# First raw-Bass version of the fused DLRM tower: embedding gathers, pairwise dot products and the three-layer top MLP, with looped engine programs and hand-written semaphores

A Trainium2 kernel in raw Bass, reviewed for correctness before it was run.

## The reference

~~~python
import numpy as np
import jax
import jax.numpy as jnp
def _softmax(x, axis=-1):
    return jax.nn.softmax(x, axis=axis)
def _gelu(x):
    return jax.nn.gelu(x, approximate=True)
def _silu(x):
    return jax.nn.silu(x)
def _sigmoid(x):
    return jax.nn.sigmoid(x)
def _layernorm(x, axis=-1, eps=1e-05):
    m = jnp.mean(x, axis=axis, keepdims=True)
    v = jnp.var(x, axis=axis, keepdims=True)
    return (x - m) / jnp.sqrt(v + eps)
def _scatter_add(tgt, idx, src, axis=0):
    return tgt.at[idx].add(src)
def _segment_sum(src, seg, n):
    return jax.ops.segment_sum(src, seg, n)
kernel_name = 'mk_dlrm_tower_d1_rec_r8_2349a2'
def setup_inputs(seed: int=0):
    np.random.seed(seed)
    _w = jnp.asarray
    def _rec_inputs():
        import jax
        import jax.numpy as jnp
        _tk = jax.random.key(seed)
        ids = jnp.stack([jax.random.randint(jax.random.fold_in(_tk, 200 + f), (512,), 0, v, jnp.int32) for f, v in enumerate([125000, 12500, 1250, 1250, 12500, 1000, 1000, 1000, 1250, 12500, 12500, 1250, 12500, 12500, 1250, 12500, 1000, 1250, 12500, 1000, 1250, 1250, 1250, 1250, 1000, 1250])], axis=1)
        tbl_0 = 0.05 * jax.random.normal(jax.random.fold_in(_tk, 500 + 0), (125000, 128), jnp.float32)
        tbl_1 = 0.05 * jax.random.normal(jax.random.fold_in(_tk, 500 + 1), (12500, 128), jnp.float32)
        tbl_2 = 0.05 * jax.random.normal(jax.random.fold_in(_tk, 500 + 2), (1250, 128), jnp.float32)
        tbl_3 = 0.05 * jax.random.normal(jax.random.fold_in(_tk, 500 + 3), (1250, 128), jnp.float32)
        tbl_4 = 0.05 * jax.random.normal(jax.random.fold_in(_tk, 500 + 4), (12500, 128), jnp.float32)
        tbl_5 = 0.05 * jax.random.normal(jax.random.fold_in(_tk, 500 + 5), (1000, 128), jnp.float32)
        tbl_6 = 0.05 * jax.random.normal(jax.random.fold_in(_tk, 500 + 6), (1000, 128), jnp.float32)
        tbl_7 = 0.05 * jax.random.normal(jax.random.fold_in(_tk, 500 + 7), (1000, 128), jnp.float32)
        tbl_8 = 0.05 * jax.random.normal(jax.random.fold_in(_tk, 500 + 8), (1250, 128), jnp.float32)
        tbl_9 = 0.05 * jax.random.normal(jax.random.fold_in(_tk, 500 + 9), (12500, 128), jnp.float32)
        tbl_10 = 0.05 * jax.random.normal(jax.random.fold_in(_tk, 500 + 10), (12500, 128), jnp.float32)
        tbl_11 = 0.05 * jax.random.normal(jax.random.fold_in(_tk, 500 + 11), (1250, 128), jnp.float32)
        tbl_12 = 0.05 * jax.random.normal(jax.random.fold_in(_tk, 500 + 12), (12500, 128), jnp.float32)
        tbl_13 = 0.05 * jax.random.normal(jax.random.fold_in(_tk, 500 + 13), (12500, 128), jnp.float32)
        tbl_14 = 0.05 * jax.random.normal(jax.random.fold_in(_tk, 500 + 14), (1250, 128), jnp.float32)
        tbl_15 = 0.05 * jax.random.normal(jax.random.fold_in(_tk, 500 + 15), (12500, 128), jnp.float32)
        tbl_16 = 0.05 * jax.random.normal(jax.random.fold_in(_tk, 500 + 16), (1000, 128), jnp.float32)
        tbl_17 = 0.05 * jax.random.normal(jax.random.fold_in(_tk, 500 + 17), (1250, 128), jnp.float32)
        tbl_18 = 0.05 * jax.random.normal(jax.random.fold_in(_tk, 500 + 18), (12500, 128), jnp.float32)
        tbl_19 = 0.05 * jax.random.normal(jax.random.fold_in(_tk, 500 + 19), (1000, 128), jnp.float32)
        tbl_20 = 0.05 * jax.random.normal(jax.random.fold_in(_tk, 500 + 20), (1250, 128), jnp.float32)
        tbl_21 = 0.05 * jax.random.normal(jax.random.fold_in(_tk, 500 + 21), (1250, 128), jnp.float32)
        tbl_22 = 0.05 * jax.random.normal(jax.random.fold_in(_tk, 500 + 22), (1250, 128), jnp.float32)
        tbl_23 = 0.05 * jax.random.normal(jax.random.fold_in(_tk, 500 + 23), (1250, 128), jnp.float32)
        tbl_24 = 0.05 * jax.random.normal(jax.random.fold_in(_tk, 500 + 24), (1000, 128), jnp.float32)
        tbl_25 = 0.05 * jax.random.normal(jax.random.fold_in(_tk, 500 + 25), (1250, 128), jnp.float32)
        _rk = jax.random.fold_in(_tk, 7)
        r_dense_features = -0.000520686 + 1.00062 * jax.random.normal(jax.random.fold_in(_rk, 101), (512, 128), jnp.float32)
        W_top1 = 0.0405887 * jax.random.normal(jax.random.fold_in(_tk, 801), (607, 512), jnp.float32)
        W_top2 = 0.0441942 * jax.random.normal(jax.random.fold_in(_tk, 802), (512, 256), jnp.float32)
        W_top3 = 0.0625 * jax.random.normal(jax.random.fold_in(_tk, 803), (256, 1), jnp.float32)
        b_top1 = jnp.zeros((512,), jnp.float32)
        b_top2 = jnp.zeros((256,), jnp.float32)
        return (r_dense_features, ids, tbl_0, tbl_1, tbl_2, tbl_3, tbl_4, tbl_5, tbl_6, tbl_7, tbl_8, tbl_9, tbl_10, tbl_11, tbl_12, tbl_13, tbl_14, tbl_15, tbl_16, tbl_17, tbl_18, tbl_19, tbl_20, tbl_21, tbl_22, tbl_23, tbl_24, tbl_25, W_top1, b_top1, W_top2, b_top2, W_top3)
    r_dense_features, ids, tbl_0, tbl_1, tbl_2, tbl_3, tbl_4, tbl_5, tbl_6, tbl_7, tbl_8, tbl_9, tbl_10, tbl_11, tbl_12, tbl_13, tbl_14, tbl_15, tbl_16, tbl_17, tbl_18, tbl_19, tbl_20, tbl_21, tbl_22, tbl_23, tbl_24, tbl_25, W_top1, b_top1, W_top2, b_top2, W_top3 = _rec_inputs()
    def _L0_rec_setup():
        import jax, jax.numpy as jnp
        import numpy as np
        B, F, D = (2048, 26, 128)
        key = jax.random.key(seed)
        k1, k2 = jax.random.split(key)
        dense_features = jax.random.normal(k1, (B, D), dtype=jnp.float32)
        sparse_values = jax.random.normal(k2, (B, F, D), dtype=jnp.float32)
        return {'dense_features': dense_features, 'sparse_values': sparse_values}
    _L0_rec_all = _L0_rec_setup()
    _L0_rec_in = {k: v for k, v in _L0_rec_all.items() if k in ()}
    del _L0_rec_all
    return {'r_dense_features': r_dense_features, 'ids': ids, 'tbl_0': tbl_0, 'tbl_1': tbl_1, 'tbl_2': tbl_2, 'tbl_3': tbl_3, 'tbl_4': tbl_4, 'tbl_5': tbl_5, 'tbl_6': tbl_6, 'tbl_7': tbl_7, 'tbl_8': tbl_8, 'tbl_9': tbl_9, 'tbl_10': tbl_10, 'tbl_11': tbl_11, 'tbl_12': tbl_12, 'tbl_13': tbl_13, 'tbl_14': tbl_14, 'tbl_15': tbl_15, 'tbl_16': tbl_16, 'tbl_17': tbl_17, 'tbl_18': tbl_18, 'tbl_19': tbl_19, 'tbl_20': tbl_20, 'tbl_21': tbl_21, 'tbl_22': tbl_22, 'tbl_23': tbl_23, 'tbl_24': tbl_24, 'tbl_25': tbl_25, 'W_top1': W_top1, 'b_top1': b_top1, 'W_top2': W_top2, 'b_top2': b_top2, 'W_top3': W_top3}
def reference(r_dense_features, ids, tbl_0, tbl_1, tbl_2, tbl_3, tbl_4, tbl_5, tbl_6, tbl_7, tbl_8, tbl_9, tbl_10, tbl_11, tbl_12, tbl_13, tbl_14, tbl_15, tbl_16, tbl_17, tbl_18, tbl_19, tbl_20, tbl_21, tbl_22, tbl_23, tbl_24, tbl_25, W_top1, b_top1, W_top2, b_top2, W_top3):
    import jax
    import jax.numpy as jnp
    def _L0_rec_ref(dense_features, sparse_values):
        import jax, jax.numpy as jnp
        import numpy as np
        B, F, D = (2048, 26, 128)
        sd = jnp.einsum('bfd,bd->bf', sparse_values, dense_features)
        ss = jnp.einsum('bfd,bgd->bfg', sparse_values, sparse_values)
        iu, ju = jnp.triu_indices(F, k=1)
        pairs = ss[:, iu, ju]
        return jnp.concatenate([dense_features, sd, pairs], axis=1)
    e = jnp.stack([tbl_0[ids[:, 0]], tbl_1[ids[:, 1]], tbl_2[ids[:, 2]], tbl_3[ids[:, 3]], tbl_4[ids[:, 4]], tbl_5[ids[:, 5]], tbl_6[ids[:, 6]], tbl_7[ids[:, 7]], tbl_8[ids[:, 8]], tbl_9[ids[:, 9]], tbl_10[ids[:, 10]], tbl_11[ids[:, 11]], tbl_12[ids[:, 12]], tbl_13[ids[:, 13]], tbl_14[ids[:, 14]], tbl_15[ids[:, 15]], tbl_16[ids[:, 16]], tbl_17[ids[:, 17]], tbl_18[ids[:, 18]], tbl_19[ids[:, 19]], tbl_20[ids[:, 20]], tbl_21[ids[:, 21]], tbl_22[ids[:, 22]], tbl_23[ids[:, 23]], tbl_24[ids[:, 24]], tbl_25[ids[:, 25]]], axis=1)
    z = _L0_rec_ref(r_dense_features, e)
    z = z.reshape(z.shape[0], -1)
    h = jnp.concatenate([z, r_dense_features], axis=1)
    h = jnp.maximum(h @ W_top1 + b_top1, 0.0)
    h = jnp.maximum(h @ W_top2 + b_top2, 0.0)
    y = h @ W_top3
    return y
_drawn_inputs = setup_inputs
def setup_inputs(seed=0):
    import zlib
    import numpy as np
    out = dict(_drawn_inputs(seed))
    spreads = {'b_top1': (0.0, 0.1), 'b_top2': (0.0, 0.1)}
    factors = {}
    for name, (base, spread) in spreads.items():
        noise = np.random.default_rng([zlib.crc32(name.encode()), seed]).standard_normal(out[name].shape)
        drawn = base * np.exp(spread * noise) if base else spread * noise
        out[name] = jnp.asarray(drawn.astype(out[name].dtype))
    for name, factor in factors.items():
        out[name] = (out[name] * factor).astype(out[name].dtype)
    return out
~~~

## The kernel

A first version; none has passed the check yet.

The kernel handles the 512 samples as four tiles of 128. It gathers 26 embedding rows per sample, transposes them on TensorE, and forms a 27-by-26 block of each sample's Gram matrix (the columns of the 26 fields) by multiplying four samples at a time and keeping the diagonal blocks. The two dense slices of `W_top1` are added into one weight. The pair weights are rearranged on the host, so the dot products can be contracted in seven accumulating steps. VectorE and ScalarE share the PSUM evacuation, each with its own banks or partition quadrants, and monotonic semaphores order all engines.

~~~python
from contextlib import ExitStack
import concourse.bass as bass
from concourse import mybir
F32 = mybir.dt.float32
I32 = mybir.dt.int32
ALU = mybir.AluOpType
ACT = mybir.ActivationFunctionType
P = 128
BATCH, D, FIELDS = 512, 128, 26
H1, H2 = 512, 256
TILES = BATCH // P
SLOTS = FIELDS + 1
PITCH = 32
QUADS = P // PITCH
GROUPS = P // QUADS
HALF = GROUPS // 2
BANK = 512
COLS = QUADS * FIELDS
PER_BANK = BANK // COLS
GRAM_BANKS = HALF // PER_BANK
STEPS = -(-FIELDS // QUADS)
BATCHES = [(g, min(4, FIELDS - g)) for g in range(0, FIELDS, 4)]
NB = len(BATCHES)
NB_DVE, NB_ACT = len(BATCHES[0::2]), len(BATCHES[1::2])
OC1, OC2 = H1 // P, H2 // P
def build(nc, ins, out):
    with ExitStack() as ctx:
        def sb(name, shape, dt=F32):
            return ctx.enter_context(nc.sbuf_tensor(name, shape, dt))
        def sem(name):
            return ctx.enter_context(nc.semaphore(name))
        ids = sb("ids_sb", [P, TILES, FIELDS], I32)
        dense = sb("dense", [P, TILES, D])
        ident = sb("ident", [P, P])
        rows = sb("rows", [P, FIELDS, D])
        dense_t = sb("dense_t", [P, BATCH])
        vecs = sb("vecs", [P, P, PITCH])
        dots = sb("dots", [P, STEPS, P])
        w1_dense = sb("w1_dense", [P, 2, H1])
        w1_fold = sb("w1_fold", [P, H1])
        w1_dots = sb("w1_dots", [P, STEPS, H1])
        w2 = sb("w2", [P, OC1, H2])
        w3 = sb("w3", [P, OC2])
        b1 = sb("b1", [P, OC1])
        b2 = sb("b2", [P, OC2])
        h1 = sb("h1", [P, OC1, P])
        h2 = sb("h2", [P, OC2, P])
        y = sb("y", [P, TILES])
        ps_dve = ctx.enter_context(nc.psum_tensor("ps_dve", [P, 4, P], F32))
        ps_act = ctx.enter_context(nc.psum_tensor("ps_act", [P, 4, P], F32))
        ps_gram = ctx.enter_context(nc.psum_tensor("ps_gram", [P, GRAM_BANKS, BANK], F32))
        ps_h_dve = ctx.enter_context(nc.psum_tensor("ps_h_dve", [P, BANK], F32))
        ps_h_act = ctx.enter_context(nc.psum_tensor("ps_h_act", [P, BANK], F32))
        s_ids = sem("s_ids")
        s_dense = sem("s_dense")
        s_w1 = sem("s_w1")
        s_w2 = sem("s_w2")
        s_zero = sem("s_zero")
        s_ident = sem("s_ident")
        s_pad = sem("s_pad")
        s_fold = sem("s_fold")
        s_rows = [sem(f"s_rows{g}") for g in range(NB)]
        s_dense_tp = sem("s_dense_tp")
        s_tp = sem("s_tp")
        s_dve_read = sem("s_dve_read")
        s_act_read = sem("s_act_read")
        s_slot0 = sem("s_slot0")
        s_gram = sem("s_gram")
        s_fold_dve = sem("s_fold_dve")
        s_fold_act = sem("s_fold_act")
        s_h1 = sem("s_h1")
        s_h2 = sem("s_h2")
        s_y = sem("s_y")
        s_h_dve_read = sem("s_h_dve_read")
        s_h_act_read = sem("s_h_act_read")
        s_out = sem("s_out")
        def gram_block(s, q):
            steps = len(range(q, FIELDS, QUADS))
            src = ps_gram[PITCH * s:PITCH * (s + 1), :, 0:PER_BANK * COLS].rearrange(
                "a k (g c) -> a k g c", g=PER_BANK)
            return src[:, :, :, s * FIELDS + q:(s + 1) * FIELDS:QUADS], steps
        def dots_block(s, q, half, steps):
            dst = dots[PITCH * q:PITCH * (q + 1), 0:steps, :].rearrange(
                "a j (h k g s) -> a h s k g j", h=2, k=GRAM_BANKS, g=PER_BANK)
            return dst[:, half, s]
        def vecs_block(g0, n):
            return vecs[:, :, 1 + g0:1 + g0 + n].rearrange("d p f -> d f p")
        block = ctx.enter_context(nc.Block())
        @block.sync
        def _(sp):
            sp.dma_start(ids[:, :, :], ins["ids"].rearrange("(p t) f -> p t f", t=TILES)).then_inc(s_ids, 16)
            sp.dma_start(dense[:, :, :], ins["r_dense_features"].rearrange("(p t) d -> p t d", t=TILES)
                         ).then_inc(s_dense, 16)
            sp.dma_start(w1_dense[:, :, :], ins["w1_dense"]).then_inc(s_w1, 16)
            sp.dma_start(w1_dots[:, :, :], ins["w1_dots"]).then_inc(s_w1, 16)
            sp.dma_start(b1[:, :], ins["b_top1"]).then_inc(s_w1, 16)
            sp.dma_start(w2[:, :, :], ins["W_top2"]).then_inc(s_w2, 16)
            sp.dma_start(b2[:, :], ins["b_top2"]).then_inc(s_w2, 16)
            sp.dma_start(w3[:, :], ins["W_top3"]).then_inc(s_w2, 16)
            sp.wait_ge(s_h_dve_read, TILES * 3)
            sp.dma_start(out.rearrange("(p t) o -> p (t o)", t=TILES), y[:, :]).then_inc(s_out, 16)
            sp.wait_ge(s_out, 16)
        @block.gpsimd
        def _(pool):
            nc.gpsimd.memset(ident[:, :], 0.0).then_inc(s_zero, 1)
            pool.wait_ge(s_zero, 1)
            nc.gpsimd.affine_select(out=ident[:, :], in_=ident[:, :], compare_op=ALU.not_equal, fill=1.0,
                                    base=0, pattern=[[-1, P]], channel_multiplier=1).then_inc(s_ident, 1)
            pool.wait_ge(s_ids, 16)
            for t in range(TILES):
                for g, (f0, n) in enumerate(BATCHES):
                    if t >= 1:
                        pool.wait_ge(s_tp, (t - 1) * NB + g + 1)
                    for f in range(f0, f0 + n):
                        pool.indirect_dma_start(
                            out=rows[:, f, :], out_offset=None, in_=ins[f"tbl_{f}"],
                            in_offset=bass.IndirectOffsetOnAxis(ap=ids[:, t, f:f + 1], axis=0),
                        ).then_inc(s_rows[g], 16)
        @block.tensor
        def _(pe):
            pe.wait_ge(s_ident, 1)
            pe.wait_ge(s_dense, 16)
            for t in range(TILES):
                last = pe.transpose(ps_dve[:, t, :], dense[:, t, :], ident[:, :])
            last.then_inc(s_dense_tp, 1)
            pe.wait_ge(s_w1, 48)
            pe.wait_ge(s_w2, 48)
            pe.wait_ge(s_fold, 1)
            pe.wait_ge(s_pad, 1)
            with pe.Fori(0, TILES) as t:
                for g, (f0, n) in enumerate(BATCHES):
                    pe.wait_ge(s_rows[g], t * (16 * n) + 16 * n)
                    if g % 2 == 0:
                        ps = ps_dve
                        pe.wait_ge(s_dve_read, t * (NB_DVE + 1) + (1 + g // 2))
                    else:
                        ps = ps_act
                        pe.wait_ge(s_act_read, t * (NB_ACT + 1) + g // 2)
                    for k in range(n):
                        last = pe.transpose(ps[:, k, :], rows[:, f0 + k, :], ident[:, :])
                    last.then_inc(s_tp, 1)
                pe.wait_ge(s_slot0, t + 1)
                pe.wait_ge(s_dve_read, t * (NB_DVE + 1) + (1 + NB_DVE))
                pe.wait_ge(s_act_read, t * (NB_ACT + 1) + NB_ACT)
                for half in range(2):
                    pe.wait_ge(s_fold_dve, t * 2 + half)
                    pe.wait_ge(s_fold_act, t * 2 + half)
                    for g in range(HALF):
                        p0 = QUADS * (half * HALF + g)
                        c0 = (g % PER_BANK) * COLS
                        last = pe.matmul(ps_gram[:, g // PER_BANK, c0:c0 + COLS],
                                         vecs[:, p0:p0 + QUADS, :], vecs[:, p0:p0 + QUADS, 1:SLOTS],
                                         start=True, stop=True)
                    last.then_inc(s_gram, 1)
                for o in range(OC1):
                    ps = ps_h_act if o % 2 else ps_h_dve
                    if o % 2:
                        pe.wait_ge(s_h_act_read, t * 2 + o // 2)
                    else:
                        pe.wait_ge(s_h_dve_read, t * 3 + o // 2)
                    pe.matmul(ps[:, 0:P], w1_fold[:, o * P:(o + 1) * P],
                              dense_t[:, bass.ds(t * P, P)], start=True, stop=False)
                    if o == 0:
                        pe.wait_ge(s_fold_dve, t * 2 + 2)
                        pe.wait_ge(s_fold_act, t * 2 + 2)
                    for j in range(STEPS):
                        k = PITCH * min(QUADS, FIELDS - QUADS * j)
                        last = pe.matmul(ps[:, 0:P], w1_dots[0:k, j, o * P:(o + 1) * P],
                                         dots[0:k, j, :], start=False, stop=(j == STEPS - 1))
                    last.then_inc(s_h1, 1)
                pe.wait_ge(s_h_dve_read, t * 3 + 2)
                pe.wait_ge(s_h_act_read, t * 2 + 2)
                for o in range(OC2):
                    ps = ps_act if o % 2 else ps_dve
                    for c in range(OC1):
                        last = pe.matmul(ps[:, 0, :], w2[:, c, o * P:(o + 1) * P], h1[:, c, :],
                                         start=(c == 0), stop=(c == OC1 - 1))
                    last.then_inc(s_h2, 1)
                pe.wait_ge(s_dve_read, t * (NB_DVE + 1) + (NB_DVE + 2))
                pe.wait_ge(s_act_read, t * (NB_ACT + 1) + (NB_ACT + 1))
                for c in range(OC2):
                    last = pe.matmul(ps_h_dve[:, 0:1], h2[:, c, :], w3[:, c:c + 1],
                                     start=(c == 0), stop=(c == OC2 - 1))
                last.then_inc(s_y, 1)
        @block.vector
        def _(dve):
            nc.vector.memset(vecs[:, :, SLOTS:PITCH], 0.0).then_inc(s_pad, 1)
            dve.wait_ge(s_w1, 48)
            nc.vector.tensor_add(w1_fold[:, :], w1_dense[:, 0, :], w1_dense[:, 1, :]).then_inc(s_fold, 1)
            dve.wait_ge(s_dense_tp, 1)
            nc.vector.tensor_copy(dense_t[:, :], ps_dve[:, :, :].rearrange("d t p -> d (t p)")
                                  ).then_inc(s_dve_read, 1)
            dve.wait_ge(s_w2, 48)
            with dve.Fori(0, TILES) as t:
                for g, (f0, n) in list(enumerate(BATCHES))[0::2]:
                    dve.wait_ge(s_tp, t * NB + (g + 1))
                    nc.vector.tensor_copy(vecs_block(f0, n), ps_dve[:, 0:n, :]).then_inc(s_dve_read, 1)
                for half in range(2):
                    dve.wait_ge(s_gram, t * 2 + (half + 1))
                    for s in range(0, QUADS // 2):
                        for q in range(QUADS):
                            src, steps = gram_block(s, q)
                            last = nc.vector.tensor_copy(dots_block(s, q, half, steps), src)
                    last.then_inc(s_fold_dve, 1)
                for o in range(0, OC1, 2):
                    dve.wait_ge(s_h1, t * OC1 + (o + 1))
                    nc.vector.tensor_scalar(h1[:, o, :], ps_h_dve[:, 0:P], b1[:, o:o + 1], 0.0,
                                            ALU.add, ALU.max).then_inc(s_h_dve_read, 1)
                dve.wait_ge(s_h2, t * OC2 + 1)
                nc.vector.tensor_scalar(h2[:, 0, :], ps_dve[:, 0, :], b2[:, 0:1], 0.0,
                                        ALU.add, ALU.max).then_inc(s_dve_read, 1)
                dve.wait_ge(s_y, t + 1)
                nc.vector.tensor_copy(y[:, bass.ds(t, 1)], ps_h_dve[:, 0:1]).then_inc(s_h_dve_read, 1)
        @block.scalar
        def _(act):
            act.wait_ge(s_dve_read, 1)
            act.wait_ge(s_w1, 48)
            act.wait_ge(s_w2, 48)
            with act.Fori(0, TILES) as t:
                act.wait_ge(s_gram, t * 2)
                nc.scalar.copy(vecs[:, :, 0:1].rearrange("d p f -> d (p f)"), dense_t[:, bass.ds(t * P, P)]).then_inc(s_slot0, 1)
                for g, (f0, n) in list(enumerate(BATCHES))[1::2]:
                    act.wait_ge(s_tp, t * NB + (g + 1))
                    nc.scalar.copy(vecs_block(f0, n), ps_act[:, 0:n, :]).then_inc(s_act_read, 1)
                for half in range(2):
                    act.wait_ge(s_gram, t * 2 + (half + 1))
                    for s in range(QUADS // 2, QUADS):
                        for q in range(QUADS):
                            src, steps = gram_block(s, q)
                            last = nc.scalar.copy(dots_block(s, q, half, steps), src)
                    last.then_inc(s_fold_act, 1)
                for o in range(1, OC1, 2):
                    act.wait_ge(s_h1, t * OC1 + (o + 1))
                    nc.scalar.activation(h1[:, o, :], ps_h_act[:, 0:P], ACT.Relu,
                                         bias=b1[:, o:o + 1]).then_inc(s_h_act_read, 1)
                act.wait_ge(s_h2, t * OC2 + 2)
                nc.scalar.activation(h2[:, 1, :], ps_act[:, 0, :], ACT.Relu,
                                     bias=b2[:, 1:2]).then_inc(s_act_read, 1)
def lay_out(inputs):
    import numpy as np
    arrays = {n: np.ascontiguousarray(inputs[n])
              for n in ["r_dense_features", "ids"] + [f"tbl_{f}" for f in range(FIELDS)]}
    w1 = np.asarray(inputs["W_top1"])
    pairs = w1[D:D + SLOTS * (SLOTS - 1) // 2]
    arrays["w1_dense"] = np.ascontiguousarray(np.stack([w1[:D], w1[-D:]], axis=1))
    w1_dots = np.zeros((P, STEPS, H1), w1.dtype)
    for row, (a, b) in enumerate((a, b) for a in range(SLOTS) for b in range(a + 1, SLOTS)):
        j, q = divmod(b - 1, QUADS)
        w1_dots[PITCH * q + a, j] = pairs[row]
    arrays["w1_dots"] = w1_dots
    arrays["b_top1"] = np.ascontiguousarray(np.asarray(inputs["b_top1"]).reshape(OC1, P).T)
    arrays["b_top2"] = np.ascontiguousarray(np.asarray(inputs["b_top2"]).reshape(OC2, P).T)
    arrays["W_top2"] = np.ascontiguousarray(np.asarray(inputs["W_top2"]).reshape(OC1, P, H2).transpose(1, 0, 2))
    arrays["W_top3"] = np.ascontiguousarray(np.asarray(inputs["W_top3"]).reshape(OC2, P).T)
    return arrays
def kernel(**inputs):
    import concourse.bacc as bacc
    from concourse.bass_utils import run_bass_kernel_spmd
    nc = bacc.Bacc("TRN2", target_bir_lowering=False, num_devices=1)
    arrays = lay_out(inputs)
    ins = {n: nc.dram_tensor(f"in_{n}", a.shape, mybir.dt.from_np(a.dtype), kind="ExternalInput").ap()
           for n, a in arrays.items()}
    out = nc.dram_tensor("out_y", (BATCH, 1), F32, kind="ExternalOutput").ap()
    build(nc, ins, out)
    r = run_bass_kernel_spmd(nc, [{f"in_{n}": a for n, a in arrays.items()}], core_ids=[0])
    return r.results[0]["out_y"]
~~~

## The check

The check is the build for the chip, then a run in the instruction-level simulator with its race detector on. The run must end, and the outputs must be finite and agree with the reference within bounds. The ways it can end:

A. it passes
B. a data race: two accesses to the same memory (SBUF, PSUM or DRAM) that nothing orders, a PSUM bank conflict among them
C. a semaphore race: a wait that different increments can meet, or an increment or clear that is not ordered with a wait and can change what the wait sees
D. deadlock or hang: instructions wait on each other for ever, whether the build finds the cycle, the simulator stops, or the run times out
E. NaN or inf turns up in an output or on the way
F. wrong values: finite, but they differ from the reference by more than the check allows
G. a read of memory that was never written or still holds another tile's data, or an access out of bounds
H. the build refuses the kernel: no space, an operand or instruction that the hardware rules do not allow, or a check of the builder such as low-precision accumulation
I. the chip stops the program with an error

## The review, before the run

**PSUM budget.** `ps_dve`, `ps_act`, `ps_h_dve` and `ps_h_act` take one bank each and `ps_gram` takes four, which makes exactly eight. A Gram output is 104 columns, four per bank, so `c0:c0 + COLS` ends at 416 of 512.

**`ps_gram`.**
- PE writes it after `pe.wait_ge(s_fold_dve, t * 2 + half)` and the ScalarE twin. Each engine adds two per trip, so half 0 waits for 2t and half 1 for 2t+1.
- VectorE and ScalarE read the same banks at the same time, but `s` 0–1 is partitions 0–63 and `s` 2–3 is 64–127. The Trainium skill's PSUM page makes bank × quadrant the unit of collision, so this is safe.
- Every Gram matmul is a complete group with `start=True, stop=True`. Clearing the bank's bits therefore loses no partial sum.

**`ps_dve`.** `s_dve_read` gets 1 for `dense_t`, then 5 per trip (four batches and h2).
- PE's waits run 5t+1 to 5t+4 before the transposes, 5t+5 before Gram and h2, and 5t+6 before y.
- The next trip's first wait is 5(t+1)+1, the same 5t+6.

**`ps_act`.** Four increments per trip. PE waits for 4t, 4t+1, 4t+2, then 4t+3 and 4t+4. These match.

**`ps_h_dve` and `ps_h_act`.**
- VectorE adds three per trip (o=0, o=2, y) and ScalarE adds two. PE's waits 3t, 3t+1, 3t+2 and 2t, 2t+1, 2t+2 match.
- The output DMA waits for 12, the last y copy.

**`rows`.**
- Each `s_rows[g]` is shared by n gathers, but PE waits for the whole 16n(t+1).
- The pool issues the next tile's batch only after `s_tp` reaches (t-1)·7+g+1, so increments of two tiles cannot mix. The largest value is 256.

**`vecs`.**
- PE waits for `s_pad`, `s_slot0`, 5t+5 and 4t+3 before reading it.
- Both writers passed `s_gram` 2t in the preceding trip, so no slot is overwritten while a Gram matmul reads it.
- Slots 27–31 are zeroed once and never rewritten, so no NaN enters the stationary operand.

**`dots`.**
- VectorE and ScalarE write disjoint columns, and PE waits for 2t+2 from both.
- The next overwrite needs the next tile's `s_gram`. That follows PE's `s_h_act_read` wait of 2t+2, and ScalarE's second increment needs `s_h1` = 4t+4.
- For q = 2 and 3 only six steps are written. Step 6 uses `k = 32 * 2 = 64`, so the unwritten part is never read.

**`h1`, `h2`, `y`.** `h1` reuse is closed by `s_y` and `s_h2`. `h2` reuse follows the previous y matmul through `s_y`, or through the next tile's `s_h1`. The columns of `y` are disjoint.

**Deadlock.** PE moves through transposes, two Gram halves, four h1 chunks, h2 and y. The other engines consume in that same order, so no wait depends on work queued behind it.

**Indices.**
- Sample 4p+t is used for `ids`, `dense` and the output.
- Gram column s·26+f with f = 4j+q lands at `dots[32q + a, j, p]`, with p = 64h+16k+4g+s. The host puts pair (a, b) at `[32q + a, j]` with b-1 = 4j+q.
- Row order (0, b) and then the upper triangle equals `sd` followed by `pairs`. Entries with a ≥ b meet zero weights.
- `b1`, `w2` and `w3` are laid out to match the chunks.

**Numerics.** Everything is fp32. The h1 groups start once and then accumulate over the same columns.

**Least trust.** Several forms depend on what the builder accepts:
- `vecs[:, :, 0:1].rearrange("d p f -> d (p f)")` merges a stride-32 dim with a size-1 dim.
- The Gram matmul passes three-dimensional operands against a two-dimensional output.
- Waits and slices take loop expressions.

All are expressible in hardware: one start address, a few steps, and partitions from dim 0. A second, smaller doubt is a race detector coarser than bytes or quadrants, since `dots` and `vecs` are interleaved between two writers.

Chances: A 71%, B 8%, C 2%, D 3%, E 1%, F 3%, G 2%, H 9%, I 1%.

Forecast: A

## The result

The version passed the check.

## Why

The pass covers the whole kernel. No earlier try and no run with a part left out is shown, so the code decides which line carries which order. Every broken variant named below is not run.

**`ps_dve` counts.** VectorE adds 1 for `dense_t`, then 5 per trip. PE waits with `pe.wait_ge(s_dve_read, t * (NB_DVE + 1) + (1 + g // 2))`, with `NB_DVE` = 4. In trip 0 the batch g=2 waits for 2, which means `dense_t` and batch g=0 have both been read. Without the leading 1, that wait would be met by the `dense_t` copy alone, and transposes could overwrite batch g=0 before it was copied. With a multiplier of 4, trip 1's wait for g=2 would be 6. PE already waited for 6 before y in trip 0, so that wait would order nothing.

**`ps_gram`, two readers.** VectorE takes `for s in range(0, QUADS // 2)` and ScalarE the rest. `s` selects the source partitions, so the engines read the same banks in different quadrants. By the Trainium skill's "PSUM — Partial Sum Buffer", a collision needs the same bank and the same quadrant. A split by `q` could have put both engines into one bank and quadrant at once, because `q` changes the source columns and the destination partitions but not the source partitions. PE rewrites the banks only after `pe.wait_ge(s_fold_dve, t * 2 + half)` and its ScalarE twin.

**Shared gather semaphores.** `pe.wait_ge(s_rows[g], t * (16 * n) + 16 * n)` asks for the total of all n gathers. `pool.wait_ge(s_tp, (t - 1) * NB + g + 1)` holds back the next tile's gathers until the batch has been transposed. Without the pool's wait, later gathers could fill the count of an earlier tile and overwrite `rows`.

**Memory never written.** Two places matter:
- Slots 27–31 of `vecs` enter the stationary operand. The memset with `s_pad` fills them once, and no later copy touches them. Zero weights would not have removed a NaN from there.
- Fields 24 and 25 are the only ones in step 6, so `dots[64:128, 6, :]` is never written. `k = PITCH * min(QUADS, FIELDS - QUADS * j)` gives 64 at that step and stops short of it. A constant 128 would have read it.

**Layout.** A sample is 4p+t in `ids`, `dense` and `out`. Within a tile, p = 64h+16k+4g+s agrees between `p0 = QUADS * (half * HALF + g)` and the rearrange in `dots_block`. Field 4j+q lands at `[32q + a, j]`, where `lay_out` puts the weight. Entries with a ≥ b meet zero weights.

**Accumulation.** The first-layer group starts with `w1_fold`, and PE waits for both fold semaphores inside that open group. No other matmul is issued into that bank meanwhile. The Gram products are complete groups, so sharing a bank among four of them loses nothing.

**A wait that adds nothing.** ScalarE's `act.wait_ge(s_gram, t * 2)` asks for 0 in trip 0. Later it asks for a value that ScalarE already waited for at half 1 of the preceding trip.

**Not settled.** The pass does not show the numerical margin or which single waits are necessary. It also does not show how finely the race detector looks at the interleaved columns of `dots` and `vecs`; it shows only that nothing there was reported.

## On a chip

A simulator pass leaves open the run time and the behaviour on silicon, above all VectorE and ScalarE reading different quadrants of one PSUM bank at once. The Trainium skill's "PSUM — Partial Sum Buffer" reports such pairs clean on trn2, so no collision is expected. Nothing shown measures this kernel on a chip.

## The review in hindsight

The forecast was right, and the counting decided it. The review wrote out PE's waits on the read and fold counters as values per trip and, for `ps_dve`, joined the trips: "The next trip's first wait is 5(t+1)+1, the same 5t+6". It also closed the two NaN doors with numbers, the zeroed slots 27–31 and `k = 32 * 2 = 64` in the last step, and it saw that splitting by `s` puts the readers in different quadrants.

There are small gaps. The load and set-up guards are not walked: `pe.wait_ge(s_w1, 48)` and `pe.wait_ge(s_w2, 48)` each cover three DMAs on one semaphore, and `s_ident`, `s_fold` and `s_zero` are not mentioned. They hold, because each wait asks for the full sum.

For `dots`, the argument goes through `s_h_act_read`. The shorter reason is PE's program order: the next tile's `s_gram` comes from a matmul issued after every matmul that reads `dots`.

The largest doubt, 9% on operand forms the builder might refuse, could not be closed by reading the kernel. The build accepted them.

## What to carry to other kernels

When engines share monotonic counters inside loops, write each wait as a number for two successive trips and check that the step per trip equals all increments in one trip, and that the constant term includes one-off increments made before the loop. When two engines drain one PSUM bank together, check that their source partitions lie in different 32-partition quadrants; different columns are not enough. When the last step of a tiled contraction is partial, check that the partition range read equals the range written, because zero weights do not cancel NaN.
